# A change to a kernel

A Trainium2 kernel in raw Bass. Each change is traced through the code before it is run; then its result is given, and at the end why.

## The inputs

From the reference program:

~~~python
kernel_name = 'mk_seq_preln_d1_jaxref_r4_0e1c33'
~~~

The reference program's inputs, by name, type and shape:

~~~text
L0_attn_x: float32 [4, 2048, 256]
L0_attn_Wq: float32 [256, 256]
L0_attn_Wm: float32 [256, 256]
L0_attn_W1: float32 [256, 512]
L0_attn_W2: float32 [512, 256]
L0_attn_g1: float32 [256]
L0_attn_b1: float32 [256]
L0_attn_g2: float32 [256]
L0_attn_b2: float32 [256]
L0_ffn_sim_matrix: float32 [256, 8]
L0_ffn_gates: float32 [8]
L0_ffn_q_proj: float32 [8, 256, 128]
L0_ffn_k_proj: float32 [8, 256, 128]
L0_ffn_v_proj: float32 [8, 256, 128]
L0_ffn_o_proj: float32 [8, 128, 256]
~~~

## The kernel

This version passes the check below. Parts that the changes do not touch are left out, as marked.

~~~python
from contextlib import ExitStack
import concourse.bass as bass
from concourse import mybir
ALU = mybir.AluOpType
ACT = mybir.ActivationFunctionType
F32 = mybir.dt.float32
F32R = mybir.dt.float32r
AX_X = mybir.AxisListType.X
P = 128
TILES = 4
BLOCK = P * TILES
LN_EPS = 1e-5
ATTN_EPS = 1e-6
# ... lines 14 to 45 left out
    def __init__(self, sem, per, ahead=0):
        self.sem, self.per, self.ahead = sem, per, ahead
    def at(self, n, k=None):
        return value((n + self.ahead) * self.per + (self.per if k is None else k))
    def grant(self, eng):
        eng.sem_inc(self.sem, self.ahead * self.per)
def settle(eng, paces):
    eng.sem_inc(paces[eng.engine])
# ... lines 54 to 81 left out
def stage1(nc, t, d):
    B, NB, C = d["B"], d["NB"], d["C"]
    H = 8
    with ExitStack() as st:
# ... lines 86 to 168 left out
        paces = {e.engine: c.sem(f"pace_{k}") for k, e in enumerate((nc.sync, nc.gpsimd, nc.vector, nc.scalar))}
        with nc.Block() as block:
            @block.sync
            def _(sp):
# ... lines 173 to 185 left out
                def load_x(blk):
                    before = blk.plus(-2)
                    sp.wait_ge(h_ready.sem, h_ready.at(before.s))
                    settle(sp, paces)
                    sp.wait_ge(base_ready.sem, base_ready.at(before.s))
                    settle(sp, paces)
                    sp.dma_start(x[:, blk.par, :, :], rows(x2d, blk, C)).then_inc(x_in[blk.par].sem, 16)
                def store_base(blk):
                    sp.wait_ge(base_ready.sem, base_ready.at(blk.s))
                    settle(sp, paces)
                    sp.dma_start(rows(base2d, blk, C), base[:, blk.par, :, :]).then_inc(base_out[blk.par].sem, 16)
                def store_feat(blk):
                    sp.wait_ge(feat_ready.sem, feat_ready.at(blk.s))
                    settle(sp, paces)
# ... lines 200 to 227 left out
                settle(sp, paces)
            @block.gpsimd
            def _(pool):
# ... lines 231 to 235 left out
                pool.memset(t["minus_one"][:, :], -1.0).then_inc(consts, 1)
# ... lines 237 to 243 left out
                def row_scales(blk):
# ... lines 245 to 249 left out
                    settle(pool, paces)
                    pool.tensor_scalar(ve[:, p, :], mv[:, p, :, 1], LN_EPS, None, ALU.add).then_inc(pool_small.sem, 1)
                    pool.tensor_scalar(negmu[:, p, :], mv[:, p, :, 0], -1.0, None, ALU.mult).then_inc(pool_small.sem, 1)
                    pool.wait_ge(pool_small.sem, pool_small.at(blk.s, 1))
                    pool.tensor_tensor(rstd[:, p, :], ve[:, p, :], t["minus_half"][:, 0:TILES], ALU.pow).then_inc(pool_small.sem, 1)
                    pool.wait_ge(pool_small.sem, pool_small.at(blk.s, 3))
                    settle(pool, paces)
                    pool.tensor_scalar(rstd1[:, p, :], rstd[:, p, :], 1.0, None, ALU.add).then_inc(pool_small.sem, 1)
# ... lines 258 to 263 left out
                pool.tensor_tensor(simn[:, 1, :], simn[:, 0, :], t["half"][:, 0:8], ALU.pow).then_inc(gate_pool, 1)
# ... lines 265 to 267 left out
                pool.tensor_tensor(simn[:, 2, :], simn[:, 0, :], t["minus_one"][:, 0:8], ALU.pow).then_inc(gate_pool, 1)
                pool.wait_ge(gate_act, 1)
                pool.tensor_scalar(gates[:, 0, :], gates[:, 1, :], 1.0, None, ALU.add).then_inc(gate_pool, 1)
                pool.wait_ge(gate_pool, 4)
                pool.tensor_tensor(t["sig"][:, :], gates[:, 0, :], t["minus_one"][:, 0:8], ALU.pow).then_inc(gate_pool, 1)
                row_scales(first.plus(2))
                wqkv_raw, wo_raw = w_raw[:, 0:6 * d["E"] * d["D"]], w_raw[:, 6 * d["E"] * d["D"]:]
                def body(blk):
                    pool.wait_ge(feat_ready.sem, feat_ready.at(blk.s))
                    if blk.j == 0:
                        pool.wait_ge(ks_done.sem, ks_done.at(blk.b - 1))
                        settle(pool, paces)
                        pool.tensor_copy(fsum[:, :, :], feat[:, blk.par, :, :]).then_inc(summed.sem, 1)
                    else:
                        pool.wait_ge(summed.sem, summed.at(blk.s - 1))
                        pool.tensor_tensor(fsum[:, :, :], fsum[:, :, :], feat[:, blk.par, :, :], ALU.add).then_inc(summed.sem, 1)
# ... lines 284 to 286 left out
                    settle(pool, paces)
# ... lines 288 to 298 left out
            def _(dve):
# ... lines 300 to 304 left out
                def moments(blk):
# ... lines 306 to 310 left out
                    settle(dve, paces)
# ... lines 312 to 326 left out
                def features(blk):
# ... lines 328 to 331 left out
                    for bank in range(2):
                        dve.wait_ge(exp_ready.sem, exp_ready.at(blk.s, bank + 1))
                        dve.scalar_tensor_tensor(out=feat[:, blk.par, 2 * bank:2 * bank + 2, :],
                                                 in0=q[:, blk.par, 2 * bank:2 * bank + 2, :], scalar=0.0,
                                                 in1=expneg[:, bank, :, :], op0=ALU.max, op1=ALU.add).then_inc(feat_ready.sem, 1)
# ... lines 337 to 390 left out
            def _(act):
# ... lines 392 to 426 left out
                def body(blk):
# ... lines 428 to 442 left out
                    if blk.j == NB - 1:
# ... lines 444 to 447 left out
                        settle(act, paces)
                        act.wait_ge(fold_hi.sem, fold_hi.at(blk.b))
                        settle(act, paces)
                        act.wait_ge(fold_lo.sem, fold_lo.at(blk.b))
                        settle(act, paces)
# ... lines 453 to 460 left out
            def _(pe):
# ... lines 462 to 475 left out
                        pe.wait_ge(lo_ready.sem, lo_ready.at(blk.s, half + 1))
                    for i in range(TILES):
                        cols = slice(i * P, (i + 1) * P)
                        last = product(pe, qp[i // 2][:, i % 2, :],
                                       [((hT_hi[:, hf, cols], hT_lo[:, hf, cols]), (wq_hi[:, hf, :], wq_lo[:, hf, :]))
                                        for hf in range(2)])
                        if i % 2:
                            last.then_inc(q_done.sem, 1)
                first = Blk(0, 0, B, NB)
                pe.wait_ge(consts, 11)
                pe.wait_ge(wq_split, 3)
                for half in range(2):
                    last = pe.matmul(misc[0][:, 0:8], ones[:, :], simsq[:, half, :], start=(half == 0), stop=(half == 1))
                last.then_inc(gate_pe, 1)
                transposes(first)
                project_q(first)
                transposes(first.plus(1))
                project_q(first.plus(1))
                def values_keys(blk, tiles):
                    for i in tiles:
                        pe.wait_ge(feat_ready.sem, feat_ready.at(blk.s, i // 2 + 1))
                        for half in range(2):
                            last = pe.matmul(kvp[half][:, 0, :], q[:, blk.par, i, half * P:(half + 1) * P], feat[:, blk.par, i, :],
                                             start=(blk.j == 0 and i == 0), stop=(blk.j == NB - 1 and i == TILES - 1))
                    return last
                def fold(blk):
                    pe.wait_ge(summed.sem, summed.at(blk.s))
                    pe.wait_ge(fold_lo.sem, fold_lo.at(blk.b - 1))
                    for i in range(TILES):
                        last = pe.matmul(misc[0][:, 0:C], ones[:, :], fsum[:, i, :], start=(i == 0), stop=(i == TILES - 1))
                    last.then_inc(ks_done.sem, 1)
                    pe.wait_ge(kv_masked.sem, kv_masked.at(blk.b))
                    for half in range(2):
                        last = pe.matmul(misc[1][:, half * C:(half + 1) * C], kvT[:, half, :], wm[:, half, :], start=True, stop=True)
                    last.then_inc(g_done.sem, 1)
                    for nh in range(2):
                        for half in range(2):
                            last = pe.matmul(kvp[0][:, nh, half * P:(half + 1) * P], wm[:, half, nh * P:(nh + 1) * P],
                                             kvT[:, half, :], start=True, stop=True)
                    last.then_inc(gT_done.sem, 1)
                def fold_hidden(blk):
                    pe.wait_ge(gT_copied.sem, gT_copied.at(blk.b))
                    pe.wait_ge(ks_copied.sem, ks_copied.at(blk.b))
                    pe.wait_ge(fold_lo.sem, fold_lo.at(blk.b, 1))
                    for half in range(2):
                        for nh in range(2):
                            last = pe.matmul(misc[half][:, :], gT[:, nh, half * P:(half + 1) * P], w1[:, nh, :],
                                             start=(nh == 0), stop=(nh == 1))
                        last.then_inc(gw_done.sem, 1)
                def body(blk):
                    after = blk.plus(2)
                    values_keys(blk, (0, 1))
                    if after is not None:
                        transposes(after)
                    last = values_keys(blk, (2, 3))
                    last.then_inc(kv_read.sem, 1)
                    if blk.j == NB - 1:
                        fold(blk)
                    if after is not None:
                        project_q(after)
# ... lines 536 to 545 stand in the diff
    B, NB, C, E, D = d["B"], d["NB"], d["C"], d["E"], d["D"]
    W3 = 3 * D
    CH = TILES * E
    with ExitStack() as st:
        c = Ctx(nc, st, "b_")
        feat = c.sb("feat", [P, 2, TILES, C])
        base = c.sb("base", [P, 2, TILES, C])
        ksum = c.sb("ksum", [P, C])
        g_hi = c.sb("g_hi", [P, 2, C], F32R)
        g_lo = c.sb("g_lo", [P, 2, C], F32R)
        gw_hi = c.sb("gw_hi", [P, 2, 2 * C], F32R)
        gw_lo = c.sb("gw_lo", [P, 2, 2 * C], F32R)
        den = c.sb("den", [P, 2, TILES * 8])
        z = c.sb("z", [P, TILES * 8])
        fz = c.sb("fz", [P, TILES, C])
        fT_hi = c.sb("fT_hi", [P, 2, BLOCK], F32R)
        fT_lo = c.sb("fT_lo", [P, 2, BLOCK], F32R)
        hid_hi = c.sb("hid_hi", [P, 4, BLOCK], F32R)
        hid_lo = c.sb("hid_lo", [P, 4, BLOCK], F32R)
        g1b = c.sb("g1b", [P, C])
        g2b = c.sb("g2b", [P, C])
        b1b = c.sb("b1b", [P, C])
        b2b = c.sb("b2b", [P, C])
        b12 = c.sb("b12", [P, C])
        stats = c.sb("stats", [P, 3, TILES, 6])
        mv = c.sb("mv", [P, 3, TILES, 2])
        ve = c.sb("ve", [P, 3, TILES])
        rstd = c.sb("rstd", [P, 3, TILES])
        negmu = c.sb("negmu", [P, TILES])
        negmur = c.sb("negmur", [P, TILES])
        nrm = c.sb("nrm", [P, 4, TILES])
        rnorm = c.sb("rnorm", [P, TILES])
        u = c.sb("u", [P, TILES, C])
        x1 = c.sb("x1", [P, 2, TILES, C])
        h2 = c.sb("h2", [P, TILES, C])
        h2T_hi = c.sb("h2T_hi", [P, 2, 2, BLOCK], F32R)
        h2T_lo = c.sb("h2T_lo", [P, 2, 2, BLOCK], F32R)
        lg = c.sb("lg", [P, TILES, E])
        logit = c.sb("logit", [P, TILES, E])
        above = c.sb("above", [P, TILES, E, E])
        atleast = c.sb("atleast", [P, TILES, E, E])
        before = c.sb("before", [P, E, E])
        notbefore = c.sb("notbefore", [P, E, E])
        rank = c.sb("rank", [P, TILES, E])
        top = c.sb("top", [P, 3, TILES])
        fallback = c.sb("fallback", [P, TILES, E])
        positive = c.sb("positive", [P, TILES, E])
        mask = c.sb("mask", [P, 2, TILES, E])
        gated = c.sb("gated", [P, TILES, E])
        expo = c.sb("expo", [P, 2, TILES, E])
        halves = c.sb("halves", [P, TILES, 6])
        total = c.sb("total", [P, 2, TILES])
        route = c.sb("route", [P, 2, TILES, E])
        acc = c.sb("acc", [P, TILES, W3])
        v_hi = c.sb("v_hi", [P, 2, TILES, D], F32R)
        v_lo = c.sb("v_lo", [P, 2, TILES, D], F32R)
        qk_hi = c.sb("qk_hi", [P, 2, 2, BLOCK], F32R)
        qk_lo = c.sb("qk_lo", [P, 2, 2, BLOCK], F32R)
        F = [c.ps(f"F{i}", [P, BLOCK]) for i in range(4)]
        X = [c.ps(f"X{i}", [P, W3]) for i in range(4)]
# ... lines 606 to 610 left out
        fold_in = c.flag("fold_in", 16 * 4)
        prod_ready = c.flag("prod_ready", 1)
        den_ready = c.flag("den_ready", 1)
        z_steps = c.flag("z_steps", 2)
# ... lines 615 to 618 left out
        f_lo = c.flag("f_lo", 2)
# ... lines 620 to 662 left out
        paces = {e.engine: c.sem(f"pace_{k}") for k, e in enumerate((nc.sync, nc.gpsimd, nc.vector))}
        with nc.Block() as block:
            @block.sync
            def _(sp):
# ... lines 667 to 674 left out
                def load_fold(b):
                    r = bass.ds(value(b * P), P)
                    sp.dma_start(g_hi[:, :, :].bitcast(F32).rearrange("p h n -> p (h n)"), t["g_hi"][r, :]).then_inc(fold_in.sem, 16)
                    sp.dma_start(g_lo[:, :, :].bitcast(F32).rearrange("p h n -> p (h n)"), t["g_lo"][r, :]).then_inc(fold_in.sem, 16)
                    sp.dma_start(gw_hi[:, :, :].bitcast(F32).rearrange("p h n -> p (h n)"), t["gw_hi"][r, :]).then_inc(fold_in.sem, 16)
                    sp.dma_start(gw_lo[:, :, :].bitcast(F32).rearrange("p h n -> p (h n)"), t["gw_lo"][r, :]).then_inc(fold_in.sem, 16)
# ... lines 681 to 687 left out
                    sp.dma_start(dst[:, :], t[name].partition_broadcast(P)).then_inc(setup_in, 16)
                def body(blk):
                    nxt, after = blk.plus(1), blk.plus(2)
                    if after is not None:
                        sp.wait_ge(fz_ready.sem, fz_ready.at(blk.s))
                        settle(sp, paces)
                        load_feat(after)
                        sp.wait_ge(res_ready.sem, res_ready.at(blk.s))
                        settle(sp, paces)
                        load_base(after)
                    if blk.j == NB - 2 and after is not None:
                        sp.wait_ge(prod_ready.sem, prod_ready.at(nxt.s))
                        settle(sp, paces)
                        load_ksum(after.b)
                        sp.wait_ge(hid_done.sem, hid_done.at(nxt.s))
                        settle(sp, paces)
                        load_fold(after.b)
                    sp.wait_ge(v_lo_ready.sem, v_lo_ready.at(blk.s))
                    settle(sp, paces)
                    sp.dma_start(rows(t["v_hi"], blk, D), v_hi[:, blk.par, :, :].bitcast(F32)).then_inc(v_out[blk.par].sem, 16)
                    sp.dma_start(rows(t["v_lo"], blk, D), v_lo[:, blk.par, :, :].bitcast(F32)).then_inc(v_out[blk.par].sem, 16)
                    cols = bass.ds(value(blk.s * BLOCK), BLOCK)
                    for name, src, ready in (("T_hi", qk_hi, qk_hi_ready), ("T_lo", qk_lo, qk_lo_ready)):
                        sp.wait_ge(ready.sem, ready.at(blk.s))
                        settle(sp, paces)
                        for i, w in enumerate("qk"):
                            sp.dma_start(t[w + name][:, cols], src[:, blk.par, i, :].bitcast(F32)).then_inc(qk_out[blk.par].sem, 16)
                    if nxt is not None:
                        store_front(nxt)
                def store_front(blk):
                    sp.wait_ge(x1_steps.sem, x1_steps.at(blk.s))
                    settle(sp, paces)
                    sp.dma_start(rows(t["x1"], blk, C), x1[:, blk.par, :, :]).then_inc(x1_out[blk.par].sem, 16)
                    sp.wait_ge(route_ready.sem, route_ready.at(blk.s))
                    settle(sp, paces)
                    sp.dma_start(rows(t["route"], blk, E), route[:, blk.par, :, :]).then_inc(route_out[blk.par].sem, 16)
                store_front(first)
                loop_blocks(sp, B, NB, body)
                for par in range(2):
                    for g in (x1_out, route_out, v_out, qk_out):
                        sp.wait_ge(g[par].sem, g[par].at(turns - 1))
                        settle(sp, paces)
            @block.gpsimd
            def _(pool):
                v_lo_ready.grant(pool)
                route_ready.grant(pool)
                pool.memset(before[:, :, :], 1.0).then_inc(setup, 1)
                pool.wait_ge(setup, 1)
                pool.affine_select(out=before[:, :, :], in_=before[:, :, :], compare_op=ALU.is_gt, fill=0.0, base=0,
                                   pattern=[[1, E], [-1, E]], channel_multiplier=0).then_inc(setup, 1)
                pool.wait_ge(setup, 2)
                pool.tensor_scalar(notbefore[:, :, :], before[:, :, :], -1.0, 1.0, ALU.mult, ALU.add).then_inc(setup, 1)
                pool.wait_ge(setup_in, 64)
                pool.tensor_tensor(b12[:, :], b1b[:, :], b2b[:, :], ALU.add).then_inc(setup, 1)
                pool.wait_ge(setup, 4)
                def ksum_product(blk):
                    pool.wait_ge(feat_in[blk.par].sem, feat_in[blk.par].at(blk.turn))
                    pool.wait_ge(ks_in.sem, ks_in.at(blk.b))
                    if not (isinstance(blk.s, int) and blk.s == 0):
                        pool.wait_ge(f_transposed.sem, f_transposed.at(blk.s - 1))
# ... lines 748 to 759 stand in the diff
                def residual(blk):
                    pool.wait_ge(base_in[blk.par].sem, base_in[blk.par].at(blk.turn))
                    pool.wait_ge(x1_out[blk.par].sem, x1_out[blk.par].at(blk.turn - 1))
                    pool.tensor_tensor(x1[:, blk.par, :, :], base[:, blk.par, :, :],
                                       b12[:, :].unsqueeze(1).to_broadcast([P, TILES, C]), ALU.add).then_inc(res_ready.sem, 1)
                def rstds(blk, n):
                    pool.wait_ge(mv_ready.sem, mv_ready.at(blk.s, (n + 1) * TILES))
                    settle(pool, paces)
                    pool.tensor_scalar(ve[:, n, :], mv[:, n, :, 1], LN_EPS, None, ALU.add).then_inc(rstd_steps.sem, 1)
                    pool.wait_ge(rstd_steps.sem, rstd_steps.at(blk.s, 2 * n + 1))
                    pool.tensor_tensor(rstd[:, n, :], ve[:, n, :], t["minus_half"][:, 0:TILES], ALU.pow).then_inc(rstd_steps.sem, 1)
                def x1_scales(blk):
                    pool.wait_ge(rstd_steps.sem, rstd_steps.at(blk.s))
                    settle(pool, paces)
                    pool.tensor_scalar(negmu[:, :], mv[:, 2, :, 0], -1.0, None, ALU.mult).then_inc(h2_steps.sem, 1)
                    pool.wait_ge(h2_steps.sem, h2_steps.at(blk.s, 1))
                    pool.tensor_tensor(negmur[:, :], negmu[:, :], rstd[:, 2, :], ALU.mult).then_inc(h2_steps.sem, 1)
                    pool.tensor_scalar(nrm[:, 0, :], mv[:, 2, :, 1], float(C), None, ALU.mult).then_inc(rn_steps.sem, 1)
                    pool.wait_ge(rn_steps.sem, rn_steps.at(blk.s, 1))
                    pool.tensor_tensor(nrm[:, 1, :], nrm[:, 0, :], t["half"][:, 0:TILES], ALU.pow).then_inc(rn_steps.sem, 1)
                    pool.wait_ge(rn_steps.sem, rn_steps.at(blk.s, 2))
                    pool.tensor_tensor(nrm[:, 2, :], nrm[:, 1, :], rstd[:, 2, :], ALU.mult).then_inc(rn_steps.sem, 1)
                    pool.wait_ge(rn_steps.sem, rn_steps.at(blk.s, 3))
                    settle(pool, paces)
                    pool.tensor_scalar(nrm[:, 3, :], nrm[:, 2, :], NORM_EPS, None, ALU.max).then_inc(rn_steps.sem, 1)
                    pool.wait_ge(rn_steps.sem, rn_steps.at(blk.s, 4))
                    pool.tensor_tensor(rnorm[:, :], nrm[:, 3, :], t["minus_one"][:, 0:TILES], ALU.pow).then_inc(rn_steps.sem, 1)
                def routing(blk):
                    p = blk.par
                    pool.wait_ge(expo_ready.sem, expo_ready.at(blk.s))
                    pool.wait_ge(mask_ready.sem, mask_ready.at(blk.s))
                    pool.tensor_tensor(expo[:, 1, :, :], expo[:, 0, :, :], mask[:, p, :, :], ALU.mult).then_inc(route_steps.sem, 1)
                    pool.wait_ge(route_steps.sem, route_steps.at(blk.s, 1))
                    pool.tensor_tensor(halves[:, :, 0:4], expo[:, 1, :, 0:4], expo[:, 1, :, 4:8], ALU.add).then_inc(route_steps.sem, 1)
                    pool.wait_ge(route_steps.sem, route_steps.at(blk.s, 2))
                    pool.tensor_tensor(halves[:, :, 4:6], halves[:, :, 0:2], halves[:, :, 2:4], ALU.add).then_inc(route_steps.sem, 1)
                    pool.wait_ge(route_steps.sem, route_steps.at(blk.s, 3))
                    pool.tensor_tensor(total[:, 0, :], halves[:, :, 4], halves[:, :, 5], ALU.add).then_inc(route_steps.sem, 1)
                    pool.wait_ge(route_steps.sem, route_steps.at(blk.s, 4))
                    pool.tensor_tensor(total[:, 1, :], total[:, 0, :], t["minus_one"][:, 0:TILES], ALU.pow).then_inc(route_steps.sem, 1)
                    pool.wait_ge(route_steps.sem, route_steps.at(blk.s, 5))
                    pool.wait_ge(route_out[p].sem, route_out[p].at(blk.turn - 1))
                    pool.tensor_tensor(route[:, p, :, :], expo[:, 1, :, :],
                                       total[:, 1, :].unsqueeze(2).to_broadcast([P, TILES, E]), ALU.mult).then_inc(route_ready.sem, 1)
                def v_low(blk, i):
                    p = blk.par
                    if i == 0:
                        pool.wait_ge(v_out[p].sem, v_out[p].at(blk.turn - 1))
                    pool.wait_ge(v_hi_ready.sem, v_hi_ready.at(blk.s, i + 1))
                    pool.tensor_tensor(v_lo[:, p, i, :], acc[:, i, 2 * D:], v_hi[:, p, i, :].bitcast(F32),
                                       ALU.subtract).then_inc(v_lo_ready.sem, 1)
                ksum_product(first)
                normalise_feat(first)
                residual(first)
                ksum_product(first.plus(1))
                normalise_feat(first.plus(1))
                for n in range(3):
                    rstds(first, n)
                x1_scales(first)
# ... lines 819 to 843 left out
                    for half in range(2):
                        act.wait_ge(f_transposed.sem, f_transposed.at(blk.s, half + 1))
                        act.activation(fT_hi[:, half, :], F[half][:, :], ACT.Copy).then_inc(f_hi.sem, 1)
                def hidden_high(blk, k):
                    act.wait_ge(hid_done.sem, hid_done.at(blk.s, k + 1))
                    act.activation(hid_hi[:, k, :], F[k % 2][:, :], ACT.Relu).then_inc(h_hi.sem, 1)
                def normalise_x1(blk):
                    act.wait_ge(h2_steps.sem, h2_steps.at(blk.s))
                    act.wait_ge(x1_steps.sem, x1_steps.at(blk.s))
                    for i in range(TILES):
                        act.activation(h2[:, i, :], x1[:, blk.par, i, :], ACT.Identity, scale=rstd[:, 2, i:i + 1],
                                       bias=negmur[:, i:i + 1]).then_inc(h2_ready.sem, 1)
                def h2_high(blk):
                    for half in range(2):
                        act.wait_ge(h2_transposed.sem, h2_transposed.at(blk.s, half + 1))
                        act.activation(h2T_hi[:, blk.par, half, :], F[2 + half][:, :], ACT.Copy).then_inc(h2_hi.sem, 1)
                def gate_exp(blk):
                    act.wait_ge(expo_in.sem, expo_in.at(blk.s))
                    act.activation(expo[:, 0, :, :], gated[:, :, :], ACT.Exp).then_inc(expo_ready.sem, 1)
                def v_high(blk, i):
                    act.wait_ge(combined.sem, combined.at(blk.s, last_of_tile(i) + 1))
                    if i == 0:
                        act.wait_ge(v_out[blk.par].sem, v_out[blk.par].at(blk.turn - 1))
                    act.activation(v_hi[:, blk.par, i, :], acc[:, i, 2 * D:], ACT.Copy).then_inc(v_hi_ready.sem, 1)
                def qk_high(blk):
                    act.wait_ge(qk_out[blk.par].sem, qk_out[blk.par].at(blk.turn - 1))
                    act.wait_ge(qk_transposed.sem, qk_transposed.at(blk.s))
                    for k in range(2):
                        act.activation(qk_hi[:, blk.par, k, :], F[2 + k][:, :], ACT.Copy).then_inc(qk_hi_ready.sem, 1)
                f_high(first)
                for k in range(4):
                    hidden_high(first, k)
                normalise_x1(first)
                h2_high(first)
                f_high(first.plus(1))
                gate_exp(first)
                def body(blk):
                    nxt, after = blk.plus(1), blk.plus(2)
                    if nxt is not None:
                        for k in range(4):
                            hidden_high(nxt, k)
                        normalise_x1(nxt)
                    v_high(blk, 0)
                    v_high(blk, 1)
                    if nxt is not None:
                        h2_high(nxt)
                        gate_exp(nxt)
                    v_high(blk, 2)
                    v_high(blk, 3)
                    if after is not None:
                        f_high(after)
                    qk_high(blk)
                loop_blocks(act, B, NB, body)
            @block.vector
            def _(dve):
                combined.grant(dve)
                qk_lo_ready.grant(dve)
                msg = [F[2 + i // 2][:, (i % 2) * C:(i % 2 + 1) * C] for i in range(TILES)]
                mlp = [F[i // 2][:, (i % 2) * C:(i % 2 + 1) * C] for i in range(TILES)]
                def denominators(blk):
# ... lines 904 to 909 stand in the diff
                                      ALU.subtract).then_inc(f_lo.sem, 1)
                def moments(blk, n, i):
                    if n == 0:
                        dve.wait_ge(msg_done.sem, msg_done.at(blk.s, i // 2 + 1))
                    elif n == 1:
                        dve.wait_ge(mlp_done.sem, mlp_done.at(blk.s, i // 2 + 1))
                    else:
                        dve.wait_ge(x1_steps.sem, x1_steps.at(blk.s, TILES + i + 1))
                    src = (msg[i], mlp[i], x1[:, blk.par, i, :])[n]
                    dve.bn_stats(stats[:, n, i, :], src).then_inc(st_ready.sem, 1)
                def gather(blk, n):
                    dve.wait_ge(st_ready.sem, st_ready.at(blk.s, (n + 1) * TILES))
                    settle(dve, paces)
                    for i in range(TILES):
                        dve.bn_aggr(mv[:, n, i, :], stats[:, n, i, :]).then_inc(mv_ready.sem, 1)
                def centre(blk, n, i):
                    dve.wait_ge(mv_ready.sem, mv_ready.at(blk.s, n * TILES + i + 1))
                    dve.scalar_tensor_tensor(out=u[:, i, :], in0=(msg, mlp)[n][i], scalar=mv[:, n, i, 0:1],
                                             in1=(g1b, g2b)[n][:, :], op0=ALU.subtract, op1=ALU.mult).then_inc(u_ready.sem, 1)
                def add_norm(blk, n, i):
                    dve.wait_ge(u_ready.sem, u_ready.at(blk.s, n * TILES + i + 1))
                    dve.wait_ge(rstd_steps.sem, rstd_steps.at(blk.s, 2 * n + 2))
                    if n == 0:
                        dve.wait_ge(res_ready.sem, res_ready.at(blk.s))
                    else:
                        dve.wait_ge(x1_steps.sem, x1_steps.at(blk.s, i + 1))
                    dve.scalar_tensor_tensor(out=x1[:, blk.par, i, :], in0=u[:, i, :], scalar=rstd[:, n, i:i + 1],
                                             in1=x1[:, blk.par, i, :], op0=ALU.mult, op1=ALU.add).then_inc(x1_steps.sem, 1)
                def hidden_low(blk, k):
                    dve.wait_ge(h_hi.sem, h_hi.at(blk.s, k + 1))
                    dve.scalar_tensor_tensor(out=hid_lo[:, k, :], in0=F[k % 2][:, :], scalar=0.0,
                                             in1=hid_hi[:, k, :].bitcast(F32), op0=ALU.max, op1=ALU.subtract).then_inc(h_lo.sem, 1)
                def h2_low(blk, half):
                    dve.wait_ge(h2_hi.sem, h2_hi.at(blk.s, half + 1))
                    dve.tensor_tensor(h2T_lo[:, blk.par, half, :], F[2 + half][:, :], h2T_hi[:, blk.par, half, :].bitcast(F32),
                                      ALU.subtract).then_inc(h2_lo.sem, 1)
                def logits(blk):
                    dve.wait_ge(rn_steps.sem, rn_steps.at(blk.s))
                    for bank in range(2):
                        dve.wait_ge(lg_done.sem, lg_done.at(blk.s, bank + 1))
                        dve.tensor_tensor(lg[:, 2 * bank:2 * bank + 2, :],
                                          F[bank][:, :].rearrange("p (t n) -> p t n", t=2)[:, :, 0:E],
                                          rnorm[:, 2 * bank:2 * bank + 2].unsqueeze(2).to_broadcast([P, 2, E]),
                                          ALU.mult).then_inc(lg_ready.sem, 1)
                def router(blk, part):
                    p = blk.par
                    def per_tile(a):
                        return a.unsqueeze(2).to_broadcast([P, TILES, E])
                    def pairs(a):
                        return a.rearrange("p t e j -> p t (e j)")
                    def order(a):
                        return a[:, :, :].rearrange("p e j -> p (e j)").unsqueeze(1).to_broadcast([P, TILES, E * E])
                    def step(k, ins):
                        ins.then_inc(gate_steps.sem, 1)
                        dve.wait_ge(gate_steps.sem, gate_steps.at(blk.s, k))
                    lj = logit[:, :, :].unsqueeze(2).to_broadcast([P, TILES, E, E])
                    le = logit[:, :, :].unsqueeze(3).to_broadcast([P, TILES, E, E])
                    if part == 0:
                        dve.wait_ge(lg_ready.sem, lg_ready.at(blk.s))
                        step(1, dve.tensor_tensor(logit[:, :, :], lg[:, :, :],
# ... lines 970 to 977 left out
                    if part == 2:
                        dve.wait_ge(pair_steps.sem, pair_steps.at(blk.s, 4))
                        dve.tensor_tensor(pairs(above), pairs(above), pairs(atleast), ALU.add).then_inc(pair_steps.sem, 1)
# ... lines 981 to 984 left out
                        dve.tensor_reduce(rank[:, :, :], above[:, :, :, :], AX_X, ALU.add).then_inc(gate_steps.sem, 1)
# ... lines 986 to 995 left out
                def combine(blk, k):
# ... lines 997 to 1005 left out
                    else:
                        dve.wait_ge(combined.sem, combined.at(blk.s, k - 1))
                        dve.scalar_tensor_tensor(out=acc[:, i, :], in0=X[k % 4][:, :], scalar=m, in1=acc[:, i, :],
                                                 op0=ALU.mult, op1=ALU.add).then_inc(combined.sem, 1)
# ... lines 1010 to 1014 left out
                def front(blk, k):
                    for bank in at(DVE_AT, "msg_moments", k):
# ... lines 1017 to 1019 left out
                            gather(blk, 0)
                    for n in at(DVE_AT, "hidden_low", k):
                        hidden_low(blk, n)
                    for i in at(DVE_AT, "msg_centre", k):
                        centre(blk, 0, i)
                    for i in at(DVE_AT, "msg_add", k):
                        add_norm(blk, 0, i)
                    for i in at(DVE_AT, "mlp_moments", k):
                        moments(blk, 1, i)
                        if i == TILES - 1:
                            gather(blk, 1)
                    for i in at(DVE_AT, "mlp_centre", k):
                        centre(blk, 1, i)
                    for i in at(DVE_AT, "mlp_add", k):
                        add_norm(blk, 1, i)
                    for i in at(DVE_AT, "x1_moments", k):
                        moments(blk, 2, i)
                        if i == TILES - 1:
                            gather(blk, 2)
                    for half in at(DVE_AT, "h2_low", k):
                        h2_low(blk, half)
                    if at(DVE_AT, "logits", k):
                        logits(blk)
                    for part in at(DVE_AT, "router", k):
                        router(blk, part)
                dve.wait_ge(setup, 4)
                denominators(first)
                f_low(first, 0)
                f_low(first, 1)
                denominators(first.plus(1))
                for k in range(CH):
                    front(first, k)
                f_low(first.plus(1), 0)
                f_low(first.plus(1), 1)
                def body(blk):
                    nxt, after = blk.plus(1), blk.plus(2)
                    for k in range(CH):
                        if nxt is not None:
                            front(nxt, k)
                        if at(DVE_AT, "denominators", k) and after is not None:
                            denominators(after)
                        combine(blk, k)
                    if after is not None:
                        f_low(after, 0)
                        f_low(after, 1)
                    dve.wait_ge(qk_out[blk.par].sem, qk_out[blk.par].at(blk.turn - 1))
                    qk_low(blk)
                loop_blocks(dve, B, NB, body)
            @block.tensor
            def _(pe):
                qk_transposed.grant(pe)
                ident = t["ident"]
                def split(hi, lo, *at):
                    return hi[(slice(None), *at)], lo[(slice(None), *at)]
                def f_transpose(blk):
                    if not (isinstance(blk.s, int) and blk.s == 0):
                        pe.wait_ge(lg_ready.sem, lg_ready.at(blk.s - 1))
                    pe.wait_ge(fz_ready.sem, fz_ready.at(blk.s))
                    for half in range(2):
                        for i in range(TILES):
# ... lines 1080 to 1093 stand in the diff
                    product(pe, F[k % 2][:, :], [(split(gw_hi, gw_lo, hf, cols), split(fT_hi, fT_lo, hf)) for hf in range(2)])\
                        .then_inc(hid_done.sem, 1)
                def mlp(blk, i):
                    pe.wait_ge(h_lo.sem, h_lo.at(blk.s))
                    cols = slice(i * P, (i + 1) * P)
                    last = product(pe, F[i // 2][:, (i % 2) * C:(i % 2 + 1) * C],
                                   [(split(hid_hi, hid_lo, k, cols), split(t["w2_hi"], t["w2_lo"], k)) for k in range(4)])
                    if i % 2:
                        last.then_inc(mlp_done.sem, 1)
                def h2_transpose(blk):
                    for half in range(2):
                        for i in range(TILES):
                            pe.wait_ge(h2_ready.sem, h2_ready.at(blk.s, i + 1))
                            last = pe.transpose(F[2 + half][:, i * P:(i + 1) * P], h2[:, i, half * P:(half + 1) * P], ident[:, :])
                        last.then_inc(h2_transposed.sem, 1)
                def gate(blk, bank):
                    pe.wait_ge(h2_lo.sem, h2_lo.at(blk.s))
                    for i in (2 * bank, 2 * bank + 1):
                        cols = slice(i * P, (i + 1) * P)
                        last = product(pe, F[i // 2][:, (i % 2) * C:(i % 2 + 1) * C],
                                       [(split(h2T_hi, h2T_lo, blk.par, hf, cols), split(t["sn_hi"], t["sn_lo"], hf)) for hf in range(2)])
                    last.then_inc(lg_done.sem, 1)
                def expert(blk, k):
                    i, e = tile_expert(k)
                    pe.wait_ge(combined.sem, combined.at(blk.s, k - 3))
                    cols = slice(i * P, (i + 1) * P)
                    pairs = []
                    for hf in range(2):
                        w = slice((hf * E + e) * W3, (hf * E + e + 1) * W3)
                        pairs.append((split(h2T_hi, h2T_lo, blk.par, hf, cols), (t["wqkv_hi"][:, w], t["wqkv_lo"][:, w])))
                    product(pe, X[k % 4][:, :], pairs).then_inc(expert_done.sem, 1)
                def qk_transpose(blk):
                    for i in range(TILES):
                        pe.wait_ge(combined.sem, combined.at(blk.s, last_of_tile(i) + 1))
                        for k in range(2):
                            last = pe.transpose(F[2 + k][:, i * P:(i + 1) * P], acc[:, i, k * D:(k + 1) * D], ident[:, :])
                    last.then_inc(qk_transposed.sem, 1)
                def front(blk, k):
                    for bank in at(PE_AT, "message", k):
                        if bank == 0:
                            pe.wait_ge(qk_lo_ready.sem, qk_lo_ready.at(blk.s - 2))
                        message(blk, bank)
                    for n in at(PE_AT, "hidden", k):
                        hidden(blk, n)
                    for i in at(PE_AT, "mlp", k):
                        mlp(blk, i)
                    if at(PE_AT, "h2_transpose", k):
                        h2_transpose(blk)
                    for bank in at(PE_AT, "gate", k):
                        gate(blk, bank)
                f_transpose(first)
                for k in range(CH):
                    front(first, k)
                f_transpose(first.plus(1))
                def body(blk):
                    nxt, after = blk.plus(1), blk.plus(2)
                    for k in range(CH):
                        if nxt is not None:
                            front(nxt, k)
                        expert(blk, k)
# ... lines 1154 to 1158 left out
    def __init__(self, sem, counts, ahead=0):
        self.sem, self.counts, self.ahead = sem, counts, ahead
    def at(self, blk, k=None):
        within = sum(self.counts[:blk.j]) + (self.counts[blk.j] if k is None else k)
        return value((blk.b + self.ahead) * sum(self.counts) + within)
    def grant(self, eng):
        eng.sem_inc(self.sem, self.ahead * sum(self.counts))
def stage3(nc, t, d):
# ... lines 1167 to 1192 left out
        for at, e in enumerate(own):
# ... lines 1194 to 1213 left out
        for at, e in enumerate(order):
# ... lines 1215 to 1221 left out
    with ExitStack() as st:
# ... lines 1223 to 1244 left out
        S = [c.ps(f"S{i}", [P, BLOCK]) for i in range(4)]
# ... lines 1246 to 1279 left out
        paces = {e.engine: c.sem(f"pace_{k}") for k, e in enumerate((nc.sync, nc.gpsimd, nc.vector))}
        with nc.Block() as block:
            @block.sync
            def _(sp):
# ... lines 1284 to 1297 left out
                def load_x1(blk):
                    sp.wait_ge(stored[blk.par].sem, stored[blk.par].at(blk.turn - 1))
                    settle(sp, paces)
# ... lines 1301 to 1309 left out
                def body(blk):
# ... lines 1311 to 1313 left out
                    if more:
                        sp.wait_ge(s_done.sem, s_done.at(blk))
                        settle(sp, paces)
                        load_k(blk.b + 1, ch)
                    if after is not None:
                        sp.wait_ge(s_done.sem, s_done.at(blk))
                        settle(sp, paces)
# ... lines 1321 to 1323 left out
                    if more:
                        sp.wait_ge(pv_done.sem, pv_done.at(blk))
                        settle(sp, paces)
                        load_v(blk.b + 1, ch)
                    sp.wait_ge(summed.sem, summed.at(blk.s))
                    settle(sp, paces)
                    sp.wait_ge(added.sem, added.at(blk.s))
                    settle(sp, paces)
                    sp.dma_start(rows(t["out2d"], place(blk), C), x1[:, blk.par, :, :]).then_inc(stored[blk.par].sem, 16)
                loop_blocks(sp, B, NB, body)
                for g in stored:
                    sp.wait_ge(g.sem, g.at(B * NB // 2 - 1))
                    settle(sp, paces)
            @block.gpsimd
            def _(pool):
# ... lines 1339 to 1343 left out
                def body(blk):
                    p = blk.par
                    pool.wait_ge(rsum_ready.sem, rsum_ready.at(blk.s))
                    pool.tensor_tensor(rsum[:, 1, :], rsum[:, 0, :], t["minus_one"][:, 0:TILES], ALU.pow).then_inc(rinv_ready.sem, 1)
# ... lines 1348 to 1352 left out
                    for q in range(OUTS):
# ... lines 1354 to 1356 left out
                        pool.tensor_tensor(x1[:, p, i, :], x1[:, p, i, :], term[:, q % 4, :], ALU.add).then_inc(added.sem, 1)
# ... lines 1358 to 1402 left out
            def _(dve):
                p_lo.grant(dve)
                summed.grant(dve)
                def scores(blk, k):
# ... lines 1407 to 1410 left out
                    if ch == n - 1:
                        dve.tensor_tensor(S[k % 4][:, i * P:(i + 1) * P], S[k % 4][:, i * P:(i + 1) * P], causal[:, :],
                                          ALU.add).then_inc(causal_done.sem, 1)
# ... lines 1414 to 1422 left out
                def row_sums(blk):
                    dve.wait_ge(exp_done.sem, exp_done.at(blk))
                    dve.tensor_reduce(rsum[:, 0, :], csum[:, blk.par, :, 0:chunks(blk)], AX_X, ALU.add).then_inc(rsum_ready.sem, 1)
                def project(blk, r):
# ... lines 1427 to 1431 left out
                    for e in range(2):
                        dve.wait_ge(summed.sem, summed.at(blk.s, r + e))
                        dve.scalar_tensor_tensor(out=acc, in0=OUT_BANKS[r % 4][:, e * C:(e + 1) * C],
                                                 scalar=weight[:, blk.par, i, 2 * g + e:2 * g + e + 1],
                                                 in1=acc, op0=ALU.mult, op1=ALU.add).then_inc(summed.sem, 1)
# ... lines 1437 to 1521 left out
def dims():
    return dict(B=4, NB=4, C=256, E=8, D=128, WCOLS=2 * 8 * 384 + 8 * 256)
def build(nc, A, out, upto=3):
# ... lines 1525 to 1528 left out
    with ExitStack() as st:
        c = Ctx(nc, st, "")
        t = dict(x2d=A["x"].rearrange("b l c -> (b l) c"), out2d=out.rearrange("b l c -> (b l) c"), **A)
# ... lines 1532 to 1543 left out
        t["minus_one"] = c.sb("minus_one", [P, 32])
# ... lines 1545 to 1577 left out
~~~

## The check

Each version is built for the chip and then run in the instruction-level simulator with its race detector on. The run must end, and the outputs must be finite and agree with the reference within bounds. A version can fail by a data race, a semaphore race, a deadlock, NaN or inf, wrong values, a read of memory that it has not written, or a refusal by the build. The simulator fills memory that was never written with NaN and refuses most reads of bytes that still belong to an earlier tile.

## Change 1, to the kernel above

~~~diff
--- before.py
+++ after.py
@@ -536,10 +536,10 @@
                     if blk.j == NB - 1:
                         fold_hidden(blk)
                 loop_blocks(pe, B, NB, body)
-PE_AT = dict(message=(3, 4), hidden=(5, 6, 7, 8), mlp=(9, 10, 11, 12), h2_transpose=(22,), gate=(25, 26))
-DVE_AT = dict(msg_moments=(4, 5), hidden_low=(6, 7, 8, 9), msg_centre=(6, 6, 7, 7), msg_add=(9, 10, 11, 12), denominators=(10,),
-              mlp_moments=(11, 11, 13, 13), mlp_centre=(14, 14, 15, 15), mlp_add=(16, 16, 17, 17),
-              x1_moments=(17, 17, 18, 18), h2_low=(23, 24), logits=(27,), router=(28, 29, 30, 31))
+PE_AT = dict(message=(3, 4), hidden=(1, 2, 4, 5), mlp=(7, 8, 9, 10), h2_transpose=(21,), gate=(25, 26))
+DVE_AT = dict(msg_moments=(4, 5), hidden_low=(3, 4, 5, 6), msg_centre=(6, 6, 7, 7), msg_add=(8, 8, 9, 9), denominators=(8,),
+              mlp_moments=(9, 9, 11, 11), mlp_centre=(12, 12, 13, 13), mlp_add=(14, 14, 15, 15),
+              x1_moments=(15, 15, 16, 16), h2_low=(23, 24), logits=(27,), router=(28, 29, 30, 31))
 def at(slots, what, k):
     return [n for n, slot in enumerate(slots[what]) if slot == k]
 def stage2(nc, t, d):
@@ -748,12 +748,7 @@
                     pool.tensor_tensor(fz[:, :, :], feat[:, blk.par, :, :],
                                        ksum[:, :].unsqueeze(1).to_broadcast([P, TILES, C]), ALU.mult).then_inc(prod_ready.sem, 1)
                 def normalise_feat(blk):
-                    pool.wait_ge(den_ready.sem, den_ready.at(blk.s))
-                    settle(pool, paces)
-                    pool.tensor_scalar(den[:, 1, :], den[:, 0, :], ATTN_EPS, None, ALU.add).then_inc(z_steps.sem, 1)
-                    pool.wait_ge(z_steps.sem, z_steps.at(blk.s, 1))
-                    pool.tensor_tensor(z[:, :], den[:, 1, :], t["minus_one"][:, :], ALU.pow).then_inc(z_steps.sem, 1)
-                    pool.wait_ge(z_steps.sem, z_steps.at(blk.s, 2))
+                    pool.wait_ge(z_steps.sem, z_steps.at(blk.s))
                     pool.tensor_tensor(fz[:, :, :].rearrange("p t (h k) -> p (t h) k", h=8),
                                        feat[:, blk.par, :, :].rearrange("p t (h k) -> p (t h) k", h=8),
                                        z[:, :].unsqueeze(2).to_broadcast([P, TILES * 8, C // 8]), ALU.mult).then_inc(fz_ready.sem, 1)
@@ -904,6 +899,11 @@
                     dve.wait_ge(prod_ready.sem, prod_ready.at(blk.s))
                     dve.tensor_reduce(den[:, 0, :], fz[:, :, :].rearrange("p t (h k) -> p (t h) k", h=8),
                                       AX_X, ALU.add).then_inc(den_ready.sem, 1)
+                    dve.wait_ge(den_ready.sem, den_ready.at(blk.s))
+                    dve.tensor_scalar(den[:, 1, :], den[:, 0, :], ATTN_EPS, None, ALU.add).then_inc(z_steps.sem, 1)
+                    dve.wait_ge(z_steps.sem, z_steps.at(blk.s, 1))
+                    settle(dve, paces)
+                    dve.reciprocal(z[:, :], den[:, 1, :]).then_inc(z_steps.sem, 1)
                 def f_low(blk, half):
                     dve.wait_ge(f_hi.sem, f_hi.at(blk.s, half + 1))
                     dve.tensor_tensor(fT_lo[:, half, :], F[half][:, :], fT_hi[:, half, :].bitcast(F32),
@@ -1080,14 +1080,15 @@
                             last = pe.transpose(F[half][:, i * P:(i + 1) * P], fz[:, i, half * P:(half + 1) * P], ident[:, :])
                         last.then_inc(f_transposed.sem, 1)
                 def message(blk, bank):
-                    pe.wait_ge(f_lo.sem, f_lo.at(blk.s))
-                    pe.wait_ge(fold_in.sem, fold_in.at(blk.b))
                     for i in (2 * bank, 2 * bank + 1):
                         cols = slice(i * P, (i + 1) * P)
                         last = product(pe, F[2 + i // 2][:, (i % 2) * C:(i % 2 + 1) * C],
                                        [(split(fT_hi, fT_lo, hf, cols), split(g_hi, g_lo, hf)) for hf in range(2)])
                     last.then_inc(msg_done.sem, 1)
                 def hidden(blk, k):
+                    if k == 0:
+                        pe.wait_ge(f_lo.sem, f_lo.at(blk.s))
+                        pe.wait_ge(fold_in.sem, fold_in.at(blk.b))
                     if k >= 2:
                         pe.wait_ge(h_lo.sem, h_lo.at(blk.s, k - 1))
                     cols = slice(k * P, (k + 1) * P)
~~~

### Trace

1. The hunks, in order.
   - PE_AT: hidden moves from 5–8 to 1, 2, 4, 5; mlp from 9–12 to 7–10; h2_transpose from 22 to 21. This touches PSUM F[0..3].
   - DVE_AT: hidden_low moves to 3–6, msg_add to 8, 8, 9, 9, denominators to 8, mlp_moments to 9 and 11, mlp_centre to 12 and 13, mlp_add to 14 and 15, x1_moments to 15 and 16.
   - `normalise_feat` loses the add and the pow on gpsimd and waits for the full `z_steps`.
   - `denominators` gains a `tensor_scalar` and a `reciprocal` on den and z, both incrementing `z_steps`.
   - `message` loses its waits on `f_lo` and `fold_in`; `hidden` takes them at `k == 0`.

2. Does message still read fT_lo and g only after they land? PE runs one queue. For each block, slot 1 runs `hidden(blk, 0)`, which waits for `f_lo.at(blk.s)` and `fold_in.at(blk.b)`. Slot 3 runs message bank 0, and slot 4 runs bank 1 and then hidden 2. Both message banks follow the wait in the same instruction stream, and `first` takes the same route. The moved wait also covers hidden, whose operands are fT and gw.

3. Can `load_fold` overwrite g_hi while a message still reads it? SP waits for `hid_done.at(nxt.s)`, all four increments. Hidden 3 is in slot 5, after message bank 1 in slot 4, and `front` puts message ahead of hidden within a slot. The Trainium skill states that matmuls start and complete in program order, so the fourth increment implies both messages are done. Had hidden 3 been placed before slot 4 this would have failed; it is not.

4. F[0] and F[1] over a block. The f transposes fill them, ACT's f_high reads them, and then f_low does after `f_hi`. Hidden 0 writes F[0] after the full `f_lo`, so both readers are finished, and hidden 1 writes F[1] under the same wait. Hidden 2 rewrites F[0] after `h_lo.at(s, 1)`, which follows hidden_low 0, itself behind `h_hi` 1. Hidden 3 waits for count 2. mlp waits for all four before writing. The gate waits for `h2_lo`, which DVE issues at 23 and 24, long after mlp_centre at 13. No bank has two engines on it unordered.

5. F[2] and F[3]: message bank 0 still has `qk_lo_ready.at(blk.s - 2)` ahead of it in `front`. The h2 transposes wait for `h2_ready`, which needs `x1_steps` complete, hence msg_centre done. Moving them to slot 21 alters no dependency.

6. Is there a PE–DVE cycle? `expert(k)` waits for `combined` count k−3, so PE may run ahead of DVE by a few slots.
   - DVE 3 (hidden_low 0) needs PE 1 and ACT; PE 4 (hidden 2) needs DVE 3.
   - DVE 4 needs message bank 0 from PE 3 and hidden 1 from PE 2; PE 5 needs hidden_low 1 at DVE 4.
   - DVE 5 needs PE 4's message and hidden 2; DVE 6 needs PE 5.
   - PE 7 (mlp 0) needs DVE 6. DVE 9 needs mlp 1 at PE 8, and DVE 11 needs mlp 3 at PE 10.
   - PE 21 needs ACT's normalise_x1, which needs DVE 15 for x1 and DVE 16's gather through gpsimd.

   Each edge runs to an earlier or equal slot that is already reachable. ACT's body still takes hidden_high 0–3, then normalise_x1, in the order these produce.

7. DVE's own order: in slot 15 mlp_add 2, 3 precede x1_moments 0, 1, which wait for x1_steps counts 5 and 6, given in slot 14. Slot 16 needs 7 and 8, given in slot 15. mlp_centre rewrites u at 12 and 13, after msg_add read it at 8 and 9; the Trainium skill says this engine's queue is strict FIFO, and each centre waits on `mv_ready` for a `bn_aggr` that DVE issues in slot 11, behind those reads, so the earlier reads are complete first. mlp_add at 14 and 15 follows the centres.

8. Could denominators at 8 lock with gpsimd? It needs `prod_ready` for `after`. That needs feat and ksum loaded and `f_transposed` for the block before, which PE issued at the end of the previous body. SP issues load_feat near the start of its body and load_ksum before it waits for hid_done. Within DVE slot 8, msg_add 0, 1 run in `front`, before denominators, and need rstds(nxt, 0), fed by the gather after msg_moments at 5. Old order: msg_add 0 at 9, then denominators at 10, then the mlp gather at 13. New order: 8, 8, 11. The sequence gpsimd meets is thus the same. Its body list is left out.

9. The new z path, counts for s = 0: `tensor_reduce` raises den_ready to 1; the DVE wait for 1 passes; `tensor_scalar` raises z_steps to 1; the wait for 1 passes; `reciprocal` raises it to 2; gpsimd waits for 2. For s = 1 the values are 2, 3, 4; for s = 15 they are 16, 31, 32. Only DVE increments z_steps now, so no foreign increment can meet a wait. The Trainium skill warns that the pipeline flush does not make a same-engine read-after-write safe; both dependent reads here have a completion wait.

10. Does z get overwritten while gpsimd still reads it? DVE writes z for block s only after `prod_ready` for s. Its product waits for `f_transposed.at(s - 1)`, which PE gives after `fz_ready` for s−1, incremented by the instruction that read z. Closed. fz is overwritten by normalise_feat only after z_steps is full, and DVE reached those increments after den_ready, so the reduce has finished reading fz.

11. Operands: den[:, 1] and z are fp32 SBUF tiles of 32 columns, legal for VectorE, and the Trainium skill names its reciprocal as the one to use. 1/(den + ATTN_EPS) equals the removed power of −1. `paces` in this stage includes nc.vector, so `settle(dve, paces)` finds its key. The new `tensor_scalar` has no settle between its wait and itself, where the removed gpsimd one had; settle only increments a pace semaphore and no printed line waits on one, so no data order is lost. What the builder wants there is not shown.

12. Weighing: the riskiest new access is message reading g and fT without its own waits. It closes with hidden 0 in slot 1 holding them, and with hidden 3 in slot 5 still last before load_fold. The z overwrite closes through `f_transposed.at(blk.s - 1)`. Residual risk lies in gpsimd's unprinted body order and in the missing settle. The forecast is that the version passes.

Verdict before the run: it passes the check (chance of passing: 82 in 100).

### Result

The version passed the check.

## Why change 1 passed

A near version failed with a data race:

~~~text
PsumBankConflict: PSUM bank conflict (core 0): Activation READ(b_F0) and the earlier PE WRITE(b_F0) both use PSUM bank 0, partitions 0-31, and nothing orders them: the earlier instruction is PE instruction #707 and engine Activation is only synchronized with PE instructions through #702.
Prior Instruction I-6697 :  PE Matmult out=[dt.float32@b_F0_set:[[512, 128], [1, 512]]] in=[dt.float32r@b_fT_lo_set:[[1024, 128], [1, 512]], dt.float32r@b_gw_hi_set:[[1024, 128], [1, 128]]] start_tensor_calc=True stop_tensor_calc=False tile_size=(128, 128) tile_position=(0, 0) 
[cut]
~~~

From that version to this one:

~~~diff
--- before.py
+++ after.py
@@ -1081,6 +1081,4 @@
                         last.then_inc(f_transposed.sem, 1)
                 def message(blk, bank):
-                    pe.wait_ge(f_lo.sem, f_lo.at(blk.s))
-                    pe.wait_ge(fold_in.sem, fold_in.at(blk.b))
                     for i in (2 * bank, 2 * bank + 1):
                         cols = slice(i * P, (i + 1) * P)
@@ -1089,4 +1087,7 @@
                     last.then_inc(msg_done.sem, 1)
                 def hidden(blk, k):
+                    if k == 0:
+                        pe.wait_ge(f_lo.sem, f_lo.at(blk.s))
+                        pe.wait_ge(fold_in.sem, fold_in.at(blk.b))
                     if k >= 2:
                         pe.wait_ge(h_lo.sem, h_lo.at(blk.s, k - 1))
~~~

The riskiest place is the moved pair of waits. `hidden` now starts in slot 1, ahead of `message` in slots 3 and 4, and `hidden(blk, 0)` overwrites `F[0]`, the bank that ACT's `f_high` and DVE's `f_low` read. At `k == 0`, `pe.wait_ge(f_lo.sem, f_lo.at(blk.s))` holds PE until both `f_low` halves are done, and each waits for its `f_high`. The same wait covers `fT_hi` and `fT_lo`; the `fold_in` wait beside it covers `gw_hi` and `gw_lo`. `message` follows in the same PE stream.

The near version kept both waits in `message`, so hidden 0 ran before them. Its message shows PE #707, a matmul of `b_fT_lo` and `b_gw_hi` writing `b_F0`, against an Activation read of `b_F0` synchronized with PE only through #702. Those operands are hidden's product; the reader, cut from the message, is likely `f_high`. Before the change, `message` in slots 3 and 4 preceded `hidden` in slot 5, so its waits protected both.

The deciding rule comes from the message and the PSUM page: two engines must not touch one bank and quadrant unordered. The new z path holds too: DVE waits between its dependent steps, and gpsimd waits for the full `z_steps`.

On a chip. No chip run of this version is shown, and a pass in the simulator leaves that open.

The trace in hindsight. None of twelve is refuted by the run. Step 4 decided it: hidden 0 writes `F[0]` only after the full `f_lo`, which is the exact order the near version lacked. Step 2 supplied the other half, since slot 1 precedes slots 3 and 4. Step 12 ranked message's operands above the `F[0]` write as the riskiest access, though the same wait closes both.

Step 8 rested partly on left-out lines: the gpsimd body, the place of PE's `f_transpose(after)`, and the condition under which `gather(blk, 0)` follows msg_moments. The pass settles, for this simulator run, the open doubts of steps 8 and 11: no deadlock arose, and the missing `settle` before the new `tensor_scalar` was accepted.

To carry over. When a schedule table moves one consumer ahead of another on the same engine, check that waits the first used to inherit from the second move with it, including waits that protect a PSUM bank about to be overwritten.
